# A change to a kernel

A Trainium2 kernel in raw Bass. Each change is traced through the code before it is run; then its result is given, and at the end why.

## The inputs

From the reference program:

~~~python
kernel_name = 'mk_recurrent_d1_jaxref_r8_d7aa6b'
~~~

The reference program's inputs, by name, type and shape:

~~~text
L0_attn_x: float32 [16, 512, 128]
L0_attn_conv_w: float32 [128, 1, 4]
L0_attn_conv_b: float32 [128]
L0_attn_W_r: float32 [128, 128]
L0_attn_b_r: float32 [128]
L0_attn_W_i: float32 [128, 128]
L0_attn_b_i: float32 [128]
L0_attn_log_a: float32 [128]
L0_attn_W_out: float32 [128, 128]
L0_attn_gamma: float32 [128]
L0_ffn_wqkv: float32 [2, 128, 1536]
L0_ffn_q_scale: float32 [2, 64]
L0_ffn_k_scale: float32 [2, 64]
L0_ffn_wo: float32 [2, 512, 128]
L0_ffn_ln_g: float32 [2, 128]
L0_ffn_ln_b: float32 [2, 128]
L0_ffn_w1: float32 [2, 128, 682]
L0_ffn_b1: float32 [2, 682]
L0_ffn_w2: float32 [2, 341, 128]
L0_ffn_b2: float32 [2, 128]
~~~

## The kernel

This version passes the check below. Parts that the changes do not touch are left out, as marked.

~~~python
from contextlib import ExitStack
import numpy as np
import concourse.bass as bass
from concourse import mybir
F32 = mybir.dt.float32
BF16 = mybir.dt.bfloat16
F32R = mybir.dt.float32r
ALU = mybir.AluOpType
ACT = mybir.ActivationFunctionType
AX = mybir.AxisListType.X
NB, L, D = 16, 512, 128
TPB = L // 128
NT = NB * TPB
# ... lines 14 to 23 left out
def program(nc, d, out):
    ctx = ExitStack()
    with ctx:
        def sb(name, shape, dt=F32):
            return ctx.enter_context(nc.sbuf_tensor(name, shape, dt))
        def sem(name):
            return ctx.enter_context(nc.semaphore(name))
        X = sb("X", [128, NB * L])
        A = sb("A", [128, NB * L])
        B = sb("B", [128, NB * L])
# ... lines 34 to 47 left out
        mv = sb("mv", [128, TPB, 2])
        rst = sb("rst", [128, TPB])
# ... lines 50 to 61 left out
        hsh = sb("hsh", [128, 2, L])
        side = sb("side", [128, 3, L])
        hT = sb("hT", [128, 2, 2, L], F32R)
        ps = ctx.enter_context(nc.psum_tensor("ps", [128, 8, 512], F32))
# ... lines 66 to 86 left out
        xr = [side[:, 0, :], side[:, 1, :]]
        xnb = side[:, 2, :]
        wk = [side[:, 0, :], side[:, 1, :]]
        wraw = B[:, 0:3 * INNER]
        qs0, qs1 = B[:, 2048:2304], oT[:, 2, 0:256]
# ... lines 92 to 94 left out
        w1 = norm[:, L:L + 2 * HID]
        w2 = norm[:, 128:L].rearrange("p (j d) -> p j d", j=3)
        xe = [oT[:, 0, :], oT[:, 1, :]]
        ge = [oT[:, 2, :], oT[:, 3, :]]
# ... lines 99 to 102 left out
        def seq(buf, b):
            return buf[:, b * L:(b + 1) * L]
        def tiles(buf):
            return buf.rearrange("p (t d) -> p t d", t=TPB)
        def heads(buf):
            return buf.rearrange("p (h e) -> p h e", e=DH)
# ... lines 109 to 117 stand in the diff
            sem(n_) for n_ in ("s_idf", "s_tab", "s_qks", "s_mask", "s_wts", "s_w1", "s_w2", "s_gam", "s_wq1", "s_hsh", "s_h2", "s_xa"))
        s_wq0 = [sem(f"s_wq0{c}") for c in range(3)]
        s_vlo = [sem(f"s_vlo{t}") for t in range(TPB)]
        s_vhi = [sem(f"s_vhi{t}") for t in range(TPB)]
        s_out = [sem("s_out0"), sem("s_out1")]
        s_qkv, s_vm, s_sim, s_tpq, s_tpk, s_tpp, s_av = (
            sem(n_) for n_ in ("s_qkv", "s_vm", "s_sim", "s_tpq", "s_tpk", "s_tpp", "s_av"))
        s_wo, s_mu, s_va, s_tx, s_mmo, s_ug, s_ua, s_y, s_gr, s_gi, s_te, s_b1 = (
# ... lines 126 to 138 stand in the diff
            sem(n_) for n_ in ("s_hxf", "s_xf", "s_cv", "s_xi", "s_a2n", "s_hs", "s_osum", "s_eg", "s_em", "s_eo"))
        s_zero, s_nmr, s_nrm, s_add, s_tn, s_pn, s_hi, s_h, s_hnlo, s_a2, s_in, s_hxlo = (
            sem(n_) for n_ in ("s_zero", "s_nmr", "s_nrm", "s_add", "s_tn", "s_pn", "s_hi", "s_h", "s_hnlo", "s_a2", "s_in", "s_hxlo"))
        def tensor(e):
            def mm(o, lhsT, rhs, start=True, stop=True):
                return e.matmul(o, lhsT, rhs, start=start, stop=stop, skip_group_check=True)
            def ln_turn(b, bank):
                e.wait_ge(s_nrm, b + 1)
                for t in range(TPB):
                    k = e.transpose(ps[:, bank, t * 128:(t + 1) * 128], xnb[:, t * 128:(t + 1) * 128], idf[:])
                k.then_inc(s_tx, 1)
            def product(o, b, t, n):
                for j, (p, q) in enumerate(THREE):
                    k = mm(o, hT[:, b % 2, p, t * 128:(t + 1) * 128], wqkv[:, q, n * 512:(n + 1) * 512], j == 0, j == 2)
                return k
            def qk_proj(l, i):
                b, t = divmod(i, TPB)
# ... lines 156 to 163 stand in the diff
                product(ps[:, 1, :], b, t, 1).then_inc(s_qkv, 1)
            def v_proj(l, i):
                n = l * NT + i
                b, t = divmod(i, TPB)
                if i == 0:
                    e.wait_ge(s_wlo, 4 * l + 3)
                if i >= 4:
                    e.wait_ge(s_o, n - 3)
                elif i:
                    e.wait_ge(s_v, n)
                product(ps[:, 7, :], b, t, 2).then_inc(s_vm, 1)
            def side_free(l, i):
                if i in (3, 4):
                    e.wait_ge(s_b1g, l + 1)
                if (b := hit(i, 5)) is not None:
                    e.wait_ge(s_xadd, 2 * (l * NB + b) + 1)
                elif (b := hit(i, 7)) is not None:
                    e.wait_ge(s_xadd, 2 * (l * NB + b) + 2)
                elif (b := hit(i, 8)) is not None:
                    e.wait_ge(s_hc, l * NB + b + 1)
                elif (b := hit(i, 10)) is not None:
                    e.wait_ge(s_rv, l * NB + b + 1)
                elif l and (b := hit(i, 6)) is not None:
                    e.wait_ge(s_osq, b + 1)
            def turn_p(l, i):
                n = l * NT + i
                e.wait_ge(s_qk, min(n + 2, l * NT + NT))
                e.wait_ge(s_kt, min(n + 2, l * NT + NT))
# ... lines 192 to 280 left out
            def up_gate(l, b, j):
                m, (o, n) = l * NB + b, CH[j]
                if b:
                    e.wait_ge(s_gl, 3 * (m - 1) + j + 1)
                elif j < 2:
                    e.wait_ge(s_e, 2 * (l + 1) * NT - 1 + j)
                else:
                    e.wait_ge(s_PT, (l + 1) * NT)
                three(l, b, 3 + j, HID + o, n).then_inc(s_ug, 1)
            def up_in(l, b, j):
# ... lines 291 to 293 left out
                elif j == 0:
                    e.wait_ge(s_wlo, 4 * (l + 1))
                    e.wait_ge(s_hnlo, m + 1)
                    e.wait_ge(s_t2, (l + 1) * NT)
# ... lines 298 to 305 left out
            def down(l, b):
                m = l * NB + b
                if b == 0:
                    e.wait_ge(s_w2lo, l + 1)
                if b:
                    e.wait_ge(s_xf, m)
                for j, (o, n) in enumerate(CH):
                    e.wait_ge(s_hxhi, 3 * m + j + 1)
# ... lines 314 to 319 left out
            def gates(b):
# ... lines 321 to 323 left out
                elif b == 2:
                    e.wait_ge(s_hc, NB)
                elif b == 3:
                    e.wait_ge(s_rv, NB)
                else:
                    e.wait_ge(s_ti, b)
                mm(ps[:, 7, :], wr[:, 0, :], cv[b % 2]).then_inc(s_gr, 1)
            def gates2(b):
                e.wait_ge(s_r, b + 1)
                mm(ps[:, 7, :], wr[:, 1, :], cv[b % 2]).then_inc(s_gi, 1)
            def end_turn(b):
                e.wait_ge(s_xf, NB + b + 1)
# ... lines 336 to 342 stand in the diff
                k.then_inc(s_te, 1)
            e.wait_ge(s_idf, 16)
            ln_turn(0, 2)
            qk_proj(0, 0)
            for l in range(DEPTH):
# ... lines 348 to 354 stand in the diff
                        side_free(l, i - 1)
                        rec_out(b, 2)
# ... lines 357 to 363 stand in the diff
                        extra = True
                    if 0 <= i - 4 < NT:
# ... lines 366 to 368 left out
                    if i == NT + 2:
                        up_in(l, 0, 0)
# ... lines 371 to 388 stand in the diff
                        e.wait_ge(s_o, l * NT + 4 * b + 2)
                        if l == 0 and b == 0:
                            e.wait_ge(s_wts, 32)
                            e.wait_ge(s_x, 3)
                        proj(l, b, 0, 2)
                    if (b := hit(i, 7)) is not None:
                        e.wait_ge(s_o, l * NT + 4 * b + 4)
                        proj(l, b, 1, 2)
                    if (b := hit(i, 8)) is not None:
# ... lines 398 to 404 stand in the diff
                            e.wait_ge(s_xf, NB)
# ... lines 406 to 411 stand in the diff
                        up(l, b)
                    if l == 0 and b < NB:
                        gates(b)
                    if b == 0:
                        up_in(l, 0, 2)
# ... lines 417 to 422 stand in the diff
                        gates2(b)
                    if b == 1:
                        if l == 0:
                            e.wait_ge(s_ti, 2)
                        mean(l, NB - 1, 7)
                    if b == 2:
                        if l == 0:
                            e.wait_ge(s_ti, 3)
# ... lines 431 to 433 left out
        def scalar(e):
            act = e.activation
            def ln_root(b):
                e.wait_ge(s_st, b + 1)
                act(rst[:], mv[:, :, 1], ACT.Ln, bias=eps_ln).then_inc(s_ln0, 1)
                e.wait_ge(s_ln0, b + 1)
                act(rst[:], rst[:], ACT.Exp, scale=-0.5).then_inc(s_ln, 1)
            def ln_keep(b, bank):
                e.wait_ge(s_tx, b + 1)
                act(seq(X, b), ps[:, bank, :], ACT.Copy).then_inc(s_x, 1)
            def rec_decay(b):
                act(seq(B, b), seq(B, b), ACT.Exp, scale=half, bias=half).then_inc(s_dec, 1)
            def rec_root2(b):
# ... lines 447 to 451 left out
            def rec_square(b, bank):
# ... lines 453 to 455 left out
                act(xnb, ps[:, bank, :], ACT.Square).then_inc(s_osq, 1)
# ... lines 457 to 461 left out
            def rec_scale(b):
                e.wait_ge(s_rms, 1)
                e.wait_ge(s_oa, b + 1)
                for t in range(TPB):
                    a = A[:, b * L + t * 128:b * L + (t + 1) * 128]
                    k = act(a, a, ACT.Copy, scale=ro[:, b, t:t + 1])
                k.then_inc(s_s, 1)
            def log_var(l, b, bank):
                m = l * NB + b
                e.wait_ge(s_va, m + 1)
                act(rsd[:], ps[:, bank, :], ACT.Ln, bias=eps_ln).then_inc(s_rv, 1)
            def root_var(l, b):
                m = l * NB + b
                e.wait_ge(s_rv, m + 1)
                act(rsd[:], rsd[:], ACT.Exp, scale=-0.5).then_inc(s_rs, 1)
            def square_hc(l, b):
# ... lines 478 to 481 left out
                act(rsd[:], sq[:], ACT.Square).then_inc(s_sqh, 1)
            def square(l, i):
                n = l * NT + i
                e.wait_ge(s_qkv, n + 1)
                if n:
                    e.wait_ge(s_ss, n)
                act(heads(sqk[:]), ps[:, 0:2, :].rearrange("p i (h e) -> p (i h) e", e=DH), ACT.Square).then_inc(s_sq, 1)
# ... lines 489 to 530 left out
            def keep_o(l, i):
# ... lines 532 to 537 left out
                act(oT[:, :, t * 128:(t + 1) * 128], ps[:, 7, :].rearrange("p (c q) -> p c q", c=4),
                    ACT.Copy).then_inc(s_o, 1)
            def split_hn(l, b):
# ... lines 541 to 544 left out
                act(hnr[:, b % 2, 0, :], seq(B, b), ACT.Copy).then_inc(s_hnhi, 1)
            def gelu(l, b, j):
# ... lines 547 to 552 left out
                act(gl[j][0:n, :], ps[0:n, 3 + j, :], ACT.Gelu, bias=b1g[0:n, 1, j:j + 1]).then_inc(s_gl, 1)
            def split_hx(l, b, j):
# ... lines 555 to 558 left out
                elif b > 1:
                    e.wait_ge(s_y, m - 1)
                act(hxr[0:n, b % 2, 0, j, :], hxf[0:n, j, :], ACT.Copy).then_inc(s_hxhi, 1)
            def conv(b):
                if b == 1:
                    e.wait_ge(s_wo, 2 * NB)
                elif b:
                    e.wait_ge(s_xi, b - 1)
                act(cv[b % 2], seq(A, b), ACT.Identity, scale=cw[3], bias=CB).then_inc(s_cv0, 1)
            def gates(b):
                e.wait_ge(s_gr, b + 1)
                e.wait_ge(s_hnlo, b + 1)
                act(seq(B, b), ps[:, 7, :], ACT.Tanh, scale=0.5, bias=hbr).then_inc(s_r, 1)
            def gates2(b):
# ... lines 573 to 575 left out
                act(ti[b % 2], ps[:, 7, :], ACT.Tanh, scale=0.5, bias=hbi).then_inc(s_ti, 1)
            def end_turn(b):
                e.wait_ge(s_te, b + 1)
# ... lines 579 to 593 stand in the diff
                    e.preload_act_table_set(ATTN)
                for i in range(NT + 4):
                    if 0 <= i - 1 < NT:
                        keep_v(l, i - 1)
                    if 0 <= i - 3 < NT:
# ... lines 599 to 605 stand in the diff
                    if 0 <= i - 4 < NT:
                        keep_o(l, i - 4)
                    if 0 < i - 1 < NT:
# ... lines 609 to 629 stand in the diff
                        if (b := hit(i, 6)) is not None:
# ... lines 631 to 642 stand in the diff
                        act(w2r[:, 0, :, :], w2, ACT.Copy).then_inc(s_w2hi, 1)
# ... lines 644 to 650 left out
                    if l == 0 and i == NT + 1:
                        e.wait_ge(s_tx, NB)
                        conv(0)
                    if l == 0 and i == 9:
                        e.wait_ge(s_dcy, 1)
                        act(ez, ax, ACT.Exp, scale=-1.0).then_inc(s_ez, 1)
                    if l == 0 and i == 10:
                        e.wait_ge(s_dcy, 2)
                        act(lnu, u, ACT.Ln).then_inc(s_lnu, 1)
# ... lines 660 to 662 left out
                for b in range(NB + 3):
# ... lines 664 to 672 left out
                    if b + 1 < NB:
# ... lines 674 to 681 stand in the diff
                    if l == 0 and 3 <= b < 6:
                        c = b - 3
                        e.wait_ge(s_wq1, 16 * (c + 1))
# ... lines 685 to 690 stand in the diff
                            for j in range(3):
# ... lines 692 to 704 left out
        def vector(e):
            def ts(o, a, s1, s2, op0, op1):
                return e.tensor_scalar(o, a, s1, s2, op0, op1)
            def ts1(o, a, s1, op0):
                return e.tensor_scalar(o, a, s1, None, op0)
            def set_decay(part):
                if part == 0:
                    e.wait_ge(s_mask, 48)
                    ts1(nx, LA, -1.0, ALU.mult).then_inc(s_dk, 1)
# ... lines 714 to 716 left out
                if part == 1:
                    e.wait_ge(s_ez, 1)
                    ts1(u, ez, 1.0, ALU.add).then_inc(s_dcy, 1)
                    e.wait_ge(s_dcy, 2)
                    e.reciprocal(ru, u)
                    ts1(dd, u, -1.0, ALU.add).then_inc(s_dk, 1)
                    e.wait_ge(s_dk, 2)
                    e.tensor_tensor(dd, ez, dd, ALU.subtract).then_inc(s_dk, 1)
                if part == 2:
                    e.wait_ge(s_lnu, 1)
                    e.wait_ge(s_dk, 3)
                    e.scalar_tensor_tensor(dd, dd, ru, lnu, ALU.mult, ALU.add).then_inc(s_dk, 1)
                    e.wait_ge(s_dk, 4)
                    e.tensor_tensor(dd, dd, mx, ALU.add).then_inc(s_dk, 1)
                    e.wait_ge(s_dk, 5)
                    ts1(half, dd, -4.0, ALU.mult)
                    ts1(hbr, BR, 0.5, ALU.mult)
                    ts1(hbi, BI, 0.5, ALU.mult)
            def ln_stats(b):
                xb = tiles(xr[b % 2])
                e.wait_ge(s_xin[b % 2], 16 * (b // 2 + 1))
                for t in range(TPB):
                    k = e.bn_stats(st[:, t, :], xb[:, t, :])
                k.then_inc(s_bn, 1)
                e.wait_ge(s_bn, b + 1)
                if b:
                    e.wait_ge(s_nrm, b)
# ... lines 744 to 749 stand in the diff
                e.tensor_tensor(wqkv[:, 1, n], x, wqkv[:, 0, n].bitcast(F32), ALU.subtract).then_inc(s_wlo, 1)
            def set_tables(l, qs):
                qv = qs.rearrange("p (i s e) -> p i s e", i=2, s=2)
                e.wait_ge(s_tab, 16 * (l + 1))
                e.wait_ge(s_qks, 96 * (l + 1))
                for i in range(2):
                    for s in range(2):
                        k = e.tensor_tensor(tabl[:, i, :, s, :], tabl[:, i, :, s, :],
                                            qv[:, i, s, :].unsqueeze(1).to_broadcast([128, TPB, DH]), ALU.mult)
                k.then_inc(s_tabm, 1)
            def rotate(l, i, part):
                n, t = l * NT + i, i % TPB
                qk = ps[:, 0:2, :].rearrange("p i (h e) -> p i h e", e=DH)
                o1 = tq[i % 2].rearrange("p (i h e) -> p i h e", i=2, e=DH)
# ... lines 764 to 769 stand in the diff
                        e.wait_ge(s_hxf, 3 * NB)
                    e.tensor_tensor(o1, qk, C, ALU.mult).then_inc(s_t2, 1)
# ... lines 772 to 778 stand in the diff
                        e.wait_ge(s_tabm, l + 1)
                e.tensor_tensor(o2[:, :, :, 32 * s:32 * s + 32], qk[:, :, :, 32 - 32 * s:64 - 32 * s],
                                S[:, :, 32 * s:32 * s + 32].unsqueeze(2).to_broadcast([128, 2, HEADS, 32]),
                                ALU.mult)
            def norm_sum(l, i):
                n = l * NT + i
                e.wait_ge(s_sq, n + 1)
                e.tensor_reduce(sums[:, :, 0], heads(sqk[:]), AX, ALU.add).then_inc(s_ss0, 1)
                e.wait_ge(s_ss0, n + 1)
                if n:
                    e.wait_ge(s_rr0, n)
                e.tensor_reduce(ss[:], sums[:], AX, ALU.max).then_inc(s_ss, 1)
            def row_max(l, i, s):
# ... lines 792 to 796 left out
                e.tensor_reduce(nm[:, 4 * s:4 * s + 4], S4, AX, ALU.max, negate=True).then_inc(s_nm, 1)
            def invert(l, i, s):
# ... lines 799 to 802 left out
                e.reciprocal(rden[:, 4 * s:4 * s + 4], den[:, 4 * s:4 * s + 4]).then_inc(s_rd, 1)
            def keep_k(l, i):
# ... lines 805 to 811 left out
                if t == 2:
                    e.wait_ge(s_kt, n)
                    e.tensor_copy(kT[:, :, 0:64], kT[:, :, 256:320])
                e.tensor_copy(kT[:, :, s0:s0 + 128], ps[:, 6, :].rearrange("p (c q) -> p c q", c=4)).then_inc(s_kt, 1)
# ... lines 816 to 834 left out
            def bias1(l):
# ... lines 836 to 841 left out
                e.tensor_tensor(b1g[0:85, :, 2:3], b1s[0:85, :, 2:3], given[0:85, :, 2:3], ALU.add).then_inc(s_b1g, 1)
            def rec_root(b):
                w = wk[b % 2]
                e.wait_ge(s_a2, b + 1)
                e.tensor_tensor(w, w, one.to_broadcast([128, L]), ALU.min).then_inc(s_a2n, 1)
            def rec_scan(b):
                a, r = seq(A, b), seq(B, b)
                e.wait_ge(s_in, b + 1)
                e.tensor_tensor_scan(a, r, a, 0.0, ALU.mult, ALU.add).then_inc(s_hs, 1)
            def rec_sum(b):
                e.wait_ge(s_osq, b + 1)
                e.tensor_reduce(ro[:, b, :], tiles(xnb), AX, ALU.add).then_inc(s_osum, 1)
            def rec_gamma(b, bank):
# ... lines 855 to 857 left out
                e.tensor_tensor(tiles(seq(A, b)), tiles(ps[:, bank, :]), gam[:].unsqueeze(1).to_broadcast([128, TPB, 128]),
                                ALU.mult).then_inc(s_oa, 1)
            def hidden(l, b, j):
# ... lines 861 to 864 left out
                e.wait_ge(s_gl, 3 * m + j + 1)
                if m % NB:
                    e.wait_ge(s_hxlo, 3 * (m - 1) + j + 1)
                e.scalar_tensor_tensor(hxf[0:n, j, :], ps[0:n, j, :], b1g[0:n, 0, j:j + 1], gl[j][0:n, :],
                                       ALU.add, ALU.mult).then_inc(s_hxf, 1)
            def down_add(l, b):
                x = seq(X, b)
                e.wait_ge(s_y, l * NB + b + 1)
                e.scalar_tensor_tensor(x, ps[:, 6, :], lcol(l, 2), x, ALU.add, ALU.add).then_inc(s_xf, 1)
            def conv(b):
                x, y = seq(A, b), cv[b % 2]
                for q, j in enumerate((2, 1, 0)):
                    if q:
                        e.wait_ge(s_cv, 3 * b + q)
                    else:
                        e.wait_ge(s_cv0, b + 1)
                    e.scalar_tensor_tensor(y[:, 3 - j:], x[:, :L - 3 + j], cw[j], y[:, 3 - j:], ALU.mult, ALU.add).then_inc(s_cv, 1)
            def gates2(b):
# ... lines 883 to 908 stand in the diff
                for i in range(NT + 4):
                    if 0 <= i - 3 < NT:
                        invert(l, i - 3, 0)
                    if (b := hit(i, 8)) is not None:
                        proj_add(l, b, 1, 2)
                    if l == 0:
                        if (b := hit(i, 6)) is not None:
                            proj_add(l, b, 0, 2)
                        if (b := hit(i, 9)) is not None:
                            centre(l, b, 2)
# ... lines 919 to 938 stand in the diff
                            rec_sum(b)
                        if (b := hit(i, 9)) is not None:
# ... lines 941 to 954 stand in the diff
                    if l and (b := hit(i, 5)) is not None:
                        proj_add(l, b, 0, 2)
                    if i < NT and (i or not l):
                        norm_sum(l, i)
# ... lines 959 to 971 stand in the diff
                        conv(0)
                    if l and i == NT + 3:
                        rec_sum(NB - 1)
                if l == 0:
                    e.wait_ge(s_gam, 16)
                    ts1(gam[:], gam[:], 0.5, ALU.mult).then_inc(s_gh, 1)
                proj_add(l, NB - 1, 1, 2)
                scale_hc(l, NB - 2)
                for b in range(NB + 3):
                    if b < NB:
                        for j in range(3):
                            hidden(l, b, j)
# ... lines 984 to 997 stand in the diff
                    if b == 1:
# ... lines 999 to 1003 left out
        def gpsimd(e):
            def tt(o, a, b_, op):
                return e.tensor_tensor(o, a, b_, op)
            def add_qk(l, i):
                n = l * NT + i
                r1 = tq[i % 2]
                e.wait_ge(s_t2, n + 1)
                tt(r1[:], r1[:], t2[:], ALU.add).then_inc(s_add, 1)
            def scale_qk(l, i):
# ... lines 1013 to 1016 left out
                tt(v, v, rr[:].unsqueeze(2).to_broadcast([128, 16, DH]), ALU.mult).then_inc(s_tn, 1)
            def normalise(l, i, s):
                n = l * NT + i
                g = slice(4 * s, 4 * s + 4)
                e.wait_ge(s_rd, 2 * n + s + 1)
                tt(P[:, g, :], P[:, g, :], rden[:, g].unsqueeze(2).to_broadcast([128, 4, 128]), ALU.mult).then_inc(s_pn, 1)
            def ln_apply(b):
# ... lines 1024 to 1047 stand in the diff
                e.wait_ge(s_dec, b + 1)
                if b == 0:
                    e.wait_ge(s_hxf, 3 * NB)
                elif b > 1:
                    e.wait_ge(s_in, b - 1)
                tt(w, r, r, ALU.mult).then_inc(s_a2, 1)
            def rec_input(b):
                a = seq(A, b)
                e.wait_ge(s_rt, b + 1)
                tt(a, a, wk[b % 2], ALU.mult).then_inc(s_in, 1)
            def split_hn(l, b):
                m = l * NB + b
                e.wait_ge(s_hnhi, m + 1)
                tt(hnr[:, b % 2, 1, :], seq(B, b), hnr[:, b % 2, 0, :].bitcast(F32), ALU.subtract).then_inc(s_hnlo, 1)
            def split_hx(l, b, j):
                m, n = l * NB + b, CH[j][1]
                e.wait_ge(s_hxhi, 3 * m + j + 1)
                tt(hxr[0:n, b % 2, 1, j, :], hxf[0:n, j, :], hxr[0:n, b % 2, 0, j, :].bitcast(F32),
                   ALU.subtract).then_inc(s_hxlo, 1)
            def no_tile():
                e.memset(kT[:, :, 0:64], 0.0)
                e.memset(Vs[0:64, 0, :], 0.0).then_inc(s_zero, 1)
# ... lines 1070 to 1096 stand in the diff
                    if 0 <= i - 1 < NT:
                        scale_qk(l, i - 1)
# ... lines 1099 to 1108 stand in the diff
                    if 0 <= b - 1 < NB:
                        for j in range(3):
# ... lines 1111 to 1113 left out
                    if l == 0 and b == 9:
                        shift_hi(1, 0)
                        shift_lo(1, 0)
        def sync(e):
            def load_x(b, buf, k):
                e.dma_start(tiles(buf), xd[b]).then_inc(s_xin[k], 16)
            def load_tables(l, qs):
                qv = qs.rearrange("p (i s e) -> p i s e", i=2, s=2)
                e.dma_start(tabl[:], d["tab"]).then_inc(s_tab, 16)
                for i, n in enumerate(("q_scale", "k_scale")):
                    e.dma_start(qv[:, i, 0, :], d[n][l].partition_broadcast(128)).then_inc(s_qks, 16)
                    e.dma_start(qv[:, i, 1, 0:32], d[n][l, 32:64].partition_broadcast(128)).then_inc(s_qks, 16)
                    e.dma_start(qv[:, i, 1, 32:64], d[n][l, 0:32].partition_broadcast(128)).then_inc(s_qks, 16)
# ... lines 1127 to 1130 left out
            def shift_rows(o, x, landed):
                e.dma_start(o[0:64, :], x[0:64, :]).then_inc(landed, 16)
                e.dma_start(o[64:128, 1:L], x[64:128, 0:L - 1]).then_inc(landed, 16)
            def shift_h(l, b):
                m = l * NB + b
                if l == 0:
# ... lines 1137 to 1147 stand in the diff
                    e.dma_start(seq(A, b), seq(X, b)).then_inc(s_xa, 16)
            def shift_h2(l, b):
                m = l * NB + b
                e.wait_ge(s_xadd, 2 * m + 2)
                if b == 0:
                    e.wait_ge(s_w2lo, l + 1)
# ... lines 1154 to 1156 left out
                shift_rows(h2, seq(X, b), s_h2)
            def shift_v(l, i):
                n, t = l * NT + i, i % TPB
                m = n // TPB
# ... lines 1161 to 1166 left out
                    e.dma_start(Vs[0:64, t, :], Vn[64:128, t - 1, :]).then_inc(s_vlo[t], 16)
                e.dma_start(Vs[64:128, t, :], Vn[0:64, t, :]).then_inc(s_vhi[t], 16)
# ... lines 1169 to 1179 stand in the diff
                e.dma_start(t_[:], d[n]).then_inc(s_wts, 16)
# ... lines 1181 to 1200 stand in the diff
                    for c in range(3):
                        if c:
                            e.wait_ge(s_wlo, 4 + c)
                        e.dma_start(oT[:, 2, :], d["wqkv"][:, 1, c * 512:(c + 1) * 512]).then_inc(s_wq1, 16)
                    e.wait_ge(s_wlo, 7)
                    load_tables(1, qs1)
                    for b in range(2):
                        shift_h(1, b)
# ... lines 1209 to 1211 left out
                else:
                    e.wait_ge(s_wo, 4 * NB)
                    for b in range(2):
                        load_x(b, xe[b], b)
                    for b in range(NB):
                        e.wait_ge(s_eo, b + 1)
                        e.dma_start(od[b], tiles(ge[b % 2])).then_inc(s_out[b % 2], 16)
                        if b + 2 < NB:
                            load_x(b + 2, xe[b % 2], b % 2)
# ... lines 1221 to 1238 left out
def constants():
# ... lines 1240 to 1257 left out
    first = ok & (k >= 64)
# ... lines 1259 to 1294 left out
~~~

## The check

Each version is built for the chip and then run in the instruction-level simulator with its race detector on. The run must end, and the outputs must be finite and agree with the reference within bounds. A version can fail by a data race, a semaphore race, a deadlock, NaN or inf, wrong values, a read of memory that it has not written, or a refusal by the build. The simulator fills memory that was never written with NaN and refuses most reads of bytes that still belong to an earlier tile. The race detector takes semaphore waits and drains, with what follows from them, as order. Queue order serves between TensorE's matmuls and transposes, except in the row-tile case below; on another engine it does not order a compute instruction's write after an earlier compute instruction's read, whatever the distance. It also counts as data races, when nothing orders them, two engines on one PSUM bank and 32-partition quadrant, reads included; two matmuls from different row tiles of one tiling mode into one bank and quadrant; and two Pool instructions in which different Q7 cores both read or both write the same 16 partitions, the cores being counted from each operand's start partition. A wait on an engine's compute instruction covers its earlier compute instructions. Most reads of SBUF or PSUM bytes last written under another tensor's name are refused, padding included.

## Change 1, to the kernel above

~~~diff
--- before.py
+++ after.py
@@ -109,9 +109,10 @@
         def hit(i, first):
             b, r = divmod(i - first, 4)
             return b if r == 0 and 0 <= b < NB else None
-        def due(i, first, start):
+        def due(i, first, ramp):
             b = hit(i, first)
-            return ([0] if i == start else []) + ([b] if b else [])
+            return [c for c in ramp if ramp[c] == i] + ([b] if b is not None and b not in ramp else [])
+        STATS, ROOT, NORM, TURN, SHIFT = {1: 0, 2: 2}, {1: 1, 2: 3}, {1: 1, 2: 4}, {1: 2, 2: 6}, {1: 3, 2: 7}
         HALF = (slice(0, 64), 0), (slice(64, 128), 1)
         s_xin = [sem("s_xin0"), sem("s_xin1")]
         s_idf, s_tab, s_qks, s_mask, s_wts, s_w1, s_w2, s_gam, s_wq1, s_hsh, s_h2, s_xa = (
@@ -126,13 +127,13 @@
             sem(n_) for n_ in ("s_wo", "s_mu", "s_va", "s_tx", "s_mmo", "s_ug", "s_ua", "s_y", "s_gr", "s_gi", "s_te", "s_b1"))
         s_sq, s_rr0, s_rr, s_PT, s_v, s_qk, s_o, s_e = (
             sem(n_) for n_ in ("s_sq", "s_rr0", "s_rr", "s_PT", "s_v", "s_qk", "s_o", "s_e"))
-        s_x, s_sqh, s_rv, s_rs, s_ln0, s_ln, s_ez, s_lnu, s_whi, s_hnhi, s_gl, s_r, s_ti, s_w2hi, s_hxhi, s_cv0 = (
+        s_x, s_sqh, s_rv, s_rs, s_ln0, s_ln, s_ez, s_lnu, s_whi, s_hnhi, s_gl, s_r, s_ti, s_w2hi, s_hxhi, s_cv0, s_h0hi = (
             sem(n_) for n_ in ("s_x", "s_sqh", "s_rv", "s_rs", "s_ln0", "s_ln", "s_ez", "s_lnu", "s_whi",
-                               "s_hnhi", "s_gl", "s_r", "s_ti", "s_w2hi", "s_hxhi", "s_cv0"))
+                               "s_hnhi", "s_gl", "s_r", "s_ti", "s_w2hi", "s_hxhi", "s_cv0", "s_h0hi"))
         s_dec, s_rt0, s_rt, s_osq, s_rms0, s_rms, s_s, s_th = (
             sem(n_) for n_ in ("s_dec", "s_rt0", "s_rt", "s_osq", "s_rms0", "s_rms", "s_s", "s_th"))
-        s_cst, s_tabm, s_t2, s_ss0, s_ss, s_nm, s_rd, s_kt, s_wlo, s_w2lo = (
-            sem(n_) for n_ in ("s_cst", "s_tabm", "s_t2", "s_ss0", "s_ss", "s_nm", "s_rd", "s_kt", "s_wlo", "s_w2lo"))
+        s_cst, s_tabm, s_t2, s_ss0, s_ss, s_nm, s_rd, s_kt, s_wlo, s_w2lo, s_h0 = (
+            sem(n_) for n_ in ("s_cst", "s_tabm", "s_t2", "s_ss0", "s_ss", "s_nm", "s_rd", "s_kt", "s_wlo", "s_w2lo", "s_h0"))
         s_bn, s_st, s_dcy, s_dk, s_xadd, s_hc, s_hn, s_b1g, s_gh, s_oa = (
             sem(n_) for n_ in ("s_bn", "s_st", "s_dcy", "s_dk", "s_xadd", "s_hc", "s_hn", "s_b1g", "s_gh", "s_oa"))
         s_hxf, s_xf, s_cv, s_xi, s_a2n, s_hs, s_osum, s_eg, s_em, s_eo = (
@@ -156,8 +157,10 @@
                 n = l * NT + i
                 if i == 0:
                     e.wait_ge(s_wlo, 4 * l + 2)
-                if t == 0:
-                    e.wait_ge(s_h, l * NB + b + 1)
+                if n == 0:
+                    e.wait_ge(s_h0, 2)
+                elif t == 0:
+                    e.wait_ge(s_h, l * NB + b)
                 if n:
                     e.wait_ge(s_t2, n)
                 product(ps[:, 0, :], b, t, 0)
@@ -336,7 +339,7 @@
                 if b == 0:
                     e.wait_ge(s_rv, 2 * NB)
                 else:
-                    e.wait_ge(s_eg, b)
+                    e.wait_ge(s_eo, b)
                 x = seq(X, b)
                 for t in range(TPB):
                     k = e.transpose(ps[:, 7, t * 128:(t + 1) * 128], x[:, t * 128:(t + 1) * 128], idf[:])
@@ -348,7 +351,7 @@
                 if l:
                     e.wait_ge(s_ti, NB)
                 for i in range(NT + 4):
-                    if 0 < i < NT:
+                    if l < i < NT:
                         qk_proj(l, i)
                     extra = False
                     if l and (b := hit(i, 6)) is not None:
@@ -357,7 +360,7 @@
                         extra = True
                     if 0 < i - 2 < NT:
                         turn_qk(l, i - 2)
-                    if l == 0 and (b := hit(i, -4)) is not None:
+                    for b in due(i, -4, {0: -1, **TURN}) if l == 0 else ():
                         e.wait_ge(s_x, b)
                         side_free(l, i - 1)
                         ln_turn(b, 2)
@@ -371,18 +374,16 @@
                         up_in(l, 0, 1)
                     if 0 <= i - 3 < NT:
                         turn_p(l, i - 3)
-                    if i == NT + 2:
-                        up_gate(l, 0, 0)
-                        up_gate(l, 0, 1)
                     if i == NT + 3:
-                        up_gate(l, 0, 2)
-                    if i == 2:
+                        for j in range(3):
+                            up_gate(l, 0, j)
+                    if i == 3:
                         bias1(l)
                     if i >= 5:
                         if not extra:
                             side_free(l, i - 1)
                         elif l == 0:
-                            e.wait_ge(s_x, hit(i, -4) + 1)
+                            e.wait_ge(s_x, hit(i, -4) + 1 if i > 7 else 3)
                         elif hit(i, 10) is not None:
                             e.wait_ge(s_osq, hit(i, 6) + 1)
                     if (b := hit(i, 5)) is not None:
@@ -398,7 +399,7 @@
                         mean(l, b, 2)
                     if (b := hit(i, 10)) is not None:
                         var(l, b, 2)
-                    if i < NT:
+                    if i < NT and (i != 1 or l == 0):
                         v_proj(l, i)
                     if i == 1:
                         if l:
@@ -406,6 +407,8 @@
                             e.wait_ge(s_gl, 3 * NB)
                             e.wait_ge(s_hxf, 3 * NB)
                         turn_qk(l, 0)
+                        if l:
+                            v_proj(l, 1)
                         sims(l, 0)
                 for b in range(NB + 3):
                     if 0 < b < NB:
@@ -417,6 +420,8 @@
                     if l == 0 and b == NB - 1:
                         e.wait_ge(s_hxf, 3 * NB - 1)
                         qk_proj(1, 0)
+                    if l == 0 and b == NB:
+                        qk_proj(1, 1)
                     if 0 <= b - 1 < NB:
                         down(l, b - 1)
                     if l == 0 and b < NB:
@@ -579,15 +584,20 @@
                 if b > 1:
                     e.wait_ge(s_out[b % 2], 16 * (b // 2))
                 act(ge[b % 2], ps[:, 7, :], ACT.Tanh, scale=0.5).then_inc(s_th, 1)
+            def first_shift():
+                act(hT[64:128, 0, :, 0:1], hsh[64:128, :, 0:1], ACT.Copy).then_inc(s_h0hi, 1)
+                e.wait_ge(s_tx, 1)
+                act(hT[0:64, 0, 0, :], ps[0:64, 2, :], ACT.Copy).then_inc(s_h0hi, 1)
+                act(hT[64:128, 0, 0, 1:L], ps[64:128, 2, 0:L - 1], ACT.Copy).then_inc(s_h0hi, 1)
             e.preload_act_table_set(ATTN)
             e.wait_ge(s_cst, 1)
             ln_root(0)
             for c in range(3):
                 if c == 2:
-                    ln_keep(0, 2)
+                    first_shift()
                 e.wait_ge(s_wq0[c], 16)
                 act(wqkv[:, 0, c * 512:(c + 1) * 512], wraw[:, c * 512:(c + 1) * 512], ACT.Copy).then_inc(s_whi, 1)
-            ln_root(1)
+            ln_keep(0, 2)
             square(0, 0)
             for l in range(DEPTH):
                 if l:
@@ -599,7 +609,7 @@
                         exps(l, i - 3, 1)
                     if 0 < i - 2 < NT:
                         keep_q(l, i - 2)
-                    if 0 < i < NT:
+                    if l < i < NT:
                         square(l, i)
                     if (b := hit(i, 11)) is not None:
                         log_var(l, b, 2)
@@ -609,21 +619,23 @@
                         norm_rt(l, i - 1)
                     if i == 0:
                         norm_rt(l, 0)
+                        if l:
+                            square(l, 1)
                     if l == 0:
                         if (b := hit(i, 11)) is not None:
                             root_var(l, b)
-                        if (b := hit(i, -4)) is not None:
+                        for b in due(i, -4, {0: -1, **TURN}):
                             ln_keep(b, 2)
                         if (b := hit(i, 10)) is not None:
                             square_hc(l, b)
-                        if (b := hit(i, -6)) is not None and b > 1:
+                        for b in due(i, -6, {0: -1, **ROOT}):
                             ln_root(b)
                     else:
-                        for b in due(i, -4, 0):
+                        for b in due(i, -4, {0: 1, 1: 2}):
                             rec_decay(b)
                         if (b := hit(i, 12)) is not None:
                             root_var(l, b)
-                        for b in due(i, 1, 2):
+                        for b in due(i, 1, {0: 3}):
                             rec_root2(b)
                         if (b := hit(i, 9)) is not None:
                             square_hc(l, b)
@@ -631,12 +643,12 @@
                             rec_square(b, 2)
                     if i == 1:
                         keep_q(l, 0)
-                    if i == 3:
+                    if i == 5:
                         e.wait_ge(s_w1, 16 * (l + 1))
                         if l == 0:
                             e.wait_ge(s_mask, 48)
                         act(w1r[:, 0, :], w1, ACT.Copy, scale=lcol(l, 0)).then_inc(s_whi, 1)
-                    if i == 5:
+                    if i == 6:
                         e.wait_ge(s_w2, 16 * (l + 1))
                         if l:
                             e.wait_ge(s_y, NB)
@@ -674,8 +686,6 @@
                         split_hn(l, b + 1)
                     if b < NB:
                         gelu(l, b, 2)
-                    if l == 0 and b + 1 < NB:
-                        conv(b + 1)
                     if l and b == NB - 1:
                         for j in range(3):
                             split_hx(l, b, j)
@@ -685,6 +695,8 @@
                         act(wqkv[:, 0, c * 512:(c + 1) * 512], oT[:, 2, :], ACT.Copy).then_inc(s_whi, 1)
                     if l == 0 and b < NB:
                         gates(b)
+                        if b + 1 < NB:
+                            conv(b + 1)
                         if b == NB - 1:
                             e.wait_ge(s_ua, 3 * NB)
                             square(1, 0)
@@ -744,6 +756,18 @@
                 for t in range(TPB):
                     k = e.bn_aggr(mv[:, t, :], st[:, t, :])
                 k.then_inc(s_st, 1)
+            def first_norm():
+                e.wait_ge(s_ln, 1)
+                for t in range(TPB):
+                    k = ts(xnb[:, t * 128:(t + 1) * 128], tiles(xr[0])[:, t, :], mv[:, t, 0:1], rst[:, t:t + 1],
+                           ALU.subtract, ALU.mult)
+                k.then_inc(s_nrm, 1)
+            def first_rest():
+                e.wait_ge(s_h0hi, 2)
+                e.tensor_tensor(hT[0:64, 0, 1, :], ps[0:64, 2, :], hT[0:64, 0, 0, :].bitcast(F32), ALU.subtract).then_inc(s_h0, 1)
+                e.wait_ge(s_h0hi, 3)
+                e.tensor_tensor(hT[64:128, 0, 1, 1:L], ps[64:128, 2, 0:L - 1], hT[64:128, 0, 0, 1:L].bitcast(F32),
+                                ALU.subtract).then_inc(s_h0, 1)
             def split_wqkv(l, c, x):
                 n = slice(c * 512, (c + 1) * 512)
                 e.wait_ge(s_whi, 4 * l + c + 1)
@@ -764,6 +788,7 @@
                 o2 = t2.rearrange("p (i h e) -> p i h e", i=2, e=DH)
                 if part == 2:
                     C = tabl[:, :, t, 0, :].unsqueeze(2).to_broadcast([128, 2, HEADS, DH])
+                    e.wait_ge(s_sq, n + 1)
                     if n > 1:
                         e.wait_ge(s_tpk, n - 1)
                     if n == NT:
@@ -772,7 +797,7 @@
                     return
                 S, s = tabl[:, :, t, 1, :], part
                 if s == 0:
-                    e.wait_ge(s_sq, n + 1)
+                    e.wait_ge(s_qkv, n + 1)
                     if n:
                         e.wait_ge(s_add, n)
                     if i == 0:
@@ -883,26 +908,27 @@
                 e.wait_ge(s_ti, b + 1)
                 e.scalar_tensor_tensor(seq(A, b), ti[b % 2], 1.0, cv[b % 2], ALU.add, ALU.mult).then_inc(s_xi, 1)
             def end_out(b):
-                g = ge[b % 2]
+                g, y = ge[b % 2], ps[:, 7, :]
                 e.wait_ge(s_th, b + 1)
-                e.scalar_tensor_tensor(g, g, 1.0, ps[:, 7, :], ALU.add, ALU.mult).then_inc(s_eg, 1)
+                e.scalar_tensor_tensor(y, g, 1.0, y, ALU.add, ALU.mult).then_inc(s_eg, 1)
                 e.wait_ge(s_eg, b + 1)
                 e.wait_ge(s_s, b + 1)
-                e.tensor_tensor(g, g, seq(A, b), ALU.mult).then_inc(s_em, 1)
+                e.tensor_tensor(y, y, seq(A, b), ALU.mult).then_inc(s_em, 1)
                 e.wait_ge(s_em, b + 1)
                 e.wait_ge(s_xin[b % 2], 16 * (NB // 2 + b // 2 + 1))
-                e.tensor_tensor(g, g, xe[b % 2], ALU.add).then_inc(s_eo, 1)
+                e.tensor_tensor(g, y, xe[b % 2], ALU.add).then_inc(s_eo, 1)
             for i, v in enumerate((1.0, LN_EPS, RMS_EPS, 8 * LN2, -LN2, 1.0 / D)):
                 e.memset(cst[:, i:i + 1], v)
             e.memset(sums[:, :, 1], 1e-24)
             e.memset(h2[64:128, 0:1], 0.0)
             e.memset(hsh[64:128, :, 0:1], 0.0).then_inc(s_cst, 1)
             ln_stats(0)
+            first_norm()
             for c in range(2):
                 split_wqkv(0, c, wraw[:, c * 512:(c + 1) * 512])
+            first_rest()
+            set_tables(0, qs0)
             split_wqkv(0, 2, wraw[:, 1024:1536])
-            set_tables(0, qs0)
-            ln_stats(1)
             for p in range(3):
                 rotate(0, 0, p)
             for l in range(DEPTH):
@@ -919,20 +945,20 @@
                     else:
                         if (b := hit(i, 13)) is not None:
                             scale_hc(l, b)
-                        for b in due(i, -2, 2):
+                        for b in due(i, -2, {0: 3, 1: 4}):
                             rec_root(b)
                     if 0 < i - 2 < NT:
                         keep_k(l, i - 2)
                     if i == 1:
                         keep_k(l, 0)
-                    if i == 3:
+                    if i == 4:
                         bias1(l)
                     if 0 <= i - 3 < NT:
                         invert(l, i - 3, 1)
                     if l == 0:
                         if (b := hit(i, 12)) is not None:
                             scale_hc(l, b)
-                        if (b := hit(i, -7)) is not None and b > 1:
+                        for b in due(i, -7, {0: -1, 1: -1, 2: -1}):
                             ln_stats(b)
                     else:
                         if (b := hit(i, 8)) is not None:
@@ -941,14 +967,14 @@
                             centre(l, b, 2)
                         if (b := hit(i, 6)) is not None:
                             rec_gamma(b, 2)
-                        for b in due(i, 3, 4):
+                        for b in due(i, 3, {0: 5}):
                             rec_scan(b)
-                    if 0 < i < NT:
+                    if l < i < NT:
                         rotate(l, i, 0)
                         rotate(l, i, 1)
                     if 0 < i - 2 < NT:
                         row_max(l, i - 2, 0)
-                    if 0 < i < NT:
+                    if l < i < NT:
                         rotate(l, i, 2)
                     if 0 < i - 2 < NT:
                         row_max(l, i - 2, 1)
@@ -959,13 +985,16 @@
                     if i == 1:
                         row_max(l, 0, 0)
                         row_max(l, 0, 1)
+                    if l == 0:
+                        for b in [c for c in STATS if STATS[c] == i]:
+                            ln_stats(b)
                     if l == 0 and 9 <= i < 12:
                         set_decay(i - 9)
-                    if i == 4:
+                    if i == 6:
                         e.wait_ge(s_whi, 4 * l + 4)
                         e.scalar_tensor_tensor(w1r[:, 1, :], w1, lcol(l, 0), w1r[:, 0, :].bitcast(F32),
                                                ALU.mult, ALU.subtract).then_inc(s_wlo, 1)
-                    if i == 6:
+                    if i == 7:
                         e.wait_ge(s_w2hi, l + 1)
                         e.tensor_tensor(w2r[:, 1, :, :], w2, w2r[:, 0, :, :].bitcast(F32), ALU.subtract).then_inc(s_w2lo, 1)
                     if l == 0 and i == NT + 2:
@@ -984,14 +1013,19 @@
                         if l == 0 and b == NB - 1:
                             for p in range(3):
                                 rotate(1, 0, p)
+                            down_add(0, NB - 2)
                             norm_sum(1, 0)
+                            rotate(1, 1, 0)
+                            rotate(1, 1, 1)
+                            down_add(0, NB - 1)
+                            rotate(1, 1, 2)
                         if l == 0 and b + 1 < NB:
                             conv(b + 1)
                     if l == 0 and 3 <= b < 6:
                         split_wqkv(1, b - 3, oT[:, 2, :])
                     if l == 0 and b == 6:
                         set_tables(1, qs1)
-                    if 0 <= b - 1 < NB:
+                    if 0 <= b - 1 < (NB if l else NB - 2):
                         down_add(l, b - 1)
                     if l == 0 and b < NB:
                         gates2(b)
@@ -1024,24 +1058,23 @@
                 xb = tiles(xr[b % 2])
                 e.wait_ge(s_ln, b + 1)
                 tt(nmr[:], mv[:, :, 0], rst[:], ALU.mult).then_inc(s_nmr, 1)
-                e.wait_ge(s_nmr, 2 * b + 1)
+                e.wait_ge(s_nmr, 2 * b - 1)
                 e.tensor_scalar(nmr[:], nmr[:], -1.0, None, ALU.mult).then_inc(s_nmr, 1)
-                e.wait_ge(s_nmr, 2 * b + 2)
-                if b:
-                    e.wait_ge(s_tx, b)
+                e.wait_ge(s_nmr, 2 * b)
+                e.wait_ge(s_tx, b)
                 for t in range(TPB):
                     k = e.tensor_scalar(xnb[:, t * 128:(t + 1) * 128], xb[:, t, :], rst[:, t:t + 1], nmr[:, t:t + 1],
                                         ALU.mult, ALU.add)
                 k.then_inc(s_nrm, 1)
             def shift_hi(l, b):
                 m = l * NB + b
-                e.wait_ge(s_hsh, 32 * (m + 1))
+                e.wait_ge(s_hsh, 32 * m)
                 if m > 1:
                     e.wait_ge(s_vm, 4 * m - 4)
                 e.tensor_scalar(hT[:, b % 2, 0, :], hsh[:, b % 2, :], 1.0, 0.0, ALU.mult, ALU.add).then_inc(s_hi, 1)
             def shift_lo(l, b):
                 m = l * NB + b
-                e.wait_ge(s_hi, m + 1)
+                e.wait_ge(s_hi, m)
                 tt(hT[:, b % 2, 1, :], hsh[:, b % 2, :], hT[:, b % 2, 0, :].bitcast(F32), ALU.subtract).then_inc(s_h, 1)
             def rec_a2(b):
                 w, r = wk[b % 2], seq(B, b)
@@ -1070,27 +1103,23 @@
             for l in range(DEPTH):
                 if l == 0:
                     no_tile()
-                    ln_apply(0)
-                    shift_hi(0, 0)
-                    shift_lo(0, 0)
-                    ln_apply(1)
                 for i in range(NT + 4):
                     if 0 <= i - 3 < NT:
                         normalise(l, i - 3, 0)
-                    if l and (b := hit(i, 2)) is not None:
+                    for b in due(i, 2, {0: 4}) if l else ():
                         rec_input(b)
                     if 0 <= i - 3 < NT:
                         normalise(l, i - 3, 1)
                     if l == 0:
-                        if (b := hit(i, -5)) is not None and b > 1:
+                        for b in due(i, -5, {0: -1, 1: -1, 2: NORM[2]}):
                             ln_apply(b)
-                        if (b := hit(i, -3)) is not None:
+                        for b in due(i, -3, {0: -1, **SHIFT}):
                             shift_hi(l, b)
                             shift_lo(l, b)
                     else:
                         if (b := hit(i, -4)) is not None:
                             shift_hi(l, b)
-                        if (b := hit(i, -3)) is not None and b > 1:
+                        for b in due(i, -3, {0: -1, 1: 3}):
                             rec_a2(b)
                         if (b := hit(i, -1)) is not None:
                             shift_lo(l, b)
@@ -1099,10 +1128,12 @@
                     if l and i == 1:
                         e.wait_ge(s_y, NB)
                         no_tile()
-                        rec_a2(0)
-                        rec_a2(1)
                     if i < NT:
                         add_qk(l, i)
+                    if l and i == 1:
+                        rec_a2(0)
+                    if l == 0 and i == NORM[1]:
+                        ln_apply(1)
                     if i == NT + 1:
                         split_hn(l, 0)
                 for b in range(NB + 3):
@@ -1137,11 +1168,12 @@
                     e.wait_ge(s_x, b + 1)
                 else:
                     e.wait_ge(s_xf, b + 1)
+                if m > 1:
+                    e.wait_ge(s_hsh, 32 * (m - 1))
+                if m > 2:
+                    e.wait_ge(s_h, m - 2)
                 if m:
-                    e.wait_ge(s_hsh, 32 * m)
-                if m > 1:
-                    e.wait_ge(s_h, m - 1)
-                shift_rows(hsh[:, b % 2, :], seq(X, b), s_hsh)
+                    shift_rows(hsh[:, b % 2, :], seq(X, b), s_hsh)
                 if l == 0:
                     if b:
                         e.wait_ge(s_xa, 16 * b)
@@ -1169,11 +1201,10 @@
             load_x(0, xr[0], 0)
             e.dma_start(idf[:], d["idf"]).then_inc(s_idf, 16)
             for c in range(3):
+                if c == 2:
+                    load_tables(0, qs0)
                 e.dma_start(wraw[:, c * 512:(c + 1) * 512], d["wqkv"][:, 0, c * 512:(c + 1) * 512]).then_inc(s_wq0[c], 16)
-            load_tables(0, qs0)
             load_x(1, xr[1], 1)
-            e.wait_ge(s_cst, 1)
-            shift_h(0, 0)
             for t_, n in ((idb, "idb"), (mask, "mask"), (cols, "cols")):
                 e.dma_start(t_[:], d[n]).then_inc(s_mask, 16)
             for t_, n in ((wo, "wo"), (wr, "wr")):
@@ -1181,20 +1212,20 @@
             load_w1(0)
             load_w2(0)
             e.dma_start(gam[:], d["gamma"].partition_broadcast(128)).then_inc(s_gam, 16)
-            for b in range(2):
-                e.wait_ge(s_nrm, b + 1)
-                load_x(b + 2, xr[b], b)
+            e.wait_ge(s_nrm, 1)
+            load_x(2, xr[0], 0)
+            shift_h(0, 0)
             for l in range(DEPTH):
                 for i in range(NT + 4):
                     if 0 <= i - 1 < NT:
                         shift_v(l, i - 1)
                     if (b := hit(i, 8)) is not None:
                         shift_h2(l, b)
-                    if (b := hit(i, -6 if l else -4)) is not None and b > l:
+                    for b in due(i, -6, {0: -1, 1: -1}) if l else due(i, -4, {0: -1, **TURN}):
                         shift_h(l, b)
-                    if l == 0 and (b := hit(i, -4)) is not None and 1 < b < NB - 2:
-                        e.wait_ge(s_nrm, b + 1)
-                        load_x(b + 2, xr[b % 2], b % 2)
+                        if l == 0 and b < NB - 2:
+                            e.wait_ge(s_nrm, b + 1)
+                            load_x(b + 2, xr[b % 2], b % 2)
                 shift_h2(l, NB - 1)
                 if l == 0:
                     e.wait_ge(s_wo, 2 * NB)
~~~

### Trace

1. The hunks, in order.
- `due` takes a ramp dictionary; the tables STATS, ROOT, NORM, TURN and SHIFT are added.
- New semaphores `s_h0hi` (scalar) and `s_h0` (vector).
- `qk_proj`: n == 0 waits `s_h0` 2; later sequences wait `s_h` one lower.
- `end_turn` waits `s_eo` in place of `s_eg` (bank 7).
- Tensor loop: tile 1 of layer 1 is projected in the layer 0 tail; `up_gate`, `bias1`, `v_proj` and the LN turns move.
- Scalar: `first_shift` is new, reading `hsh` and bank 2 and writing `hT[.., 0, ..]`; `ln_keep(0, 2)` moves after the third weight copy; `square(1, 1)`, `conv` and the ramps move.
- Vector: `first_norm` and `first_rest` are new (`xnb`, bank 2, `hT`); `rotate` swaps which part waits `s_sq` and which waits `s_qkv`; `end_out` works in bank 7; tail order changes.
- Gpsimd: `ln_apply(0)` and shift 0 are gone; `s_nmr`, `s_hsh` and `s_hi` counts drop by one unit.
- Sync: no row shift for m = 0; loads are reordered.

2. Does the start-up complete? Vector runs `ln_stats(0)` (`s_st` = 1). Scalar runs `ln_root(0)` (`s_ln` = 1). `first_norm` waits `s_ln` 1, writes `xnb`, and makes `s_nrm` 1. Tensor runs `ln_turn(0, 2)` on `s_nrm` 1 and makes `s_tx` 1. Scalar copies weight chunks 0 and 1, then enters `first_shift`, which waits `s_tx` 1. `split_wqkv` 0 and 1 need `s_whi` 1 and 2, which precede that wait. `first_rest` needs `s_h0hi` 2 and 3; `qk_proj(0, 0)` needs `s_wlo` 2 and `s_h0` 2. No cycle appears here.

3. Is every byte of `hT[:, 0]` written before `qk_proj(0, 0)` reads it? `act(hT[64:128, 0, :, 0:1], hsh[64:128, :, 0:1], ...)` covers column 0 of both high and low parts, and the zeros there stand behind `e.wait_ge(s_cst, 1)`. The other acts fill high rows 0 to 63 fully and 64 to 127 from column 1; `first_rest` does the same for low. Its `s_h0hi` waits cover the earlier column write. Coverage is complete.

4. Who reads PSUM bank 2 during start-up? Scalar's second `first_shift` act reads `ps[0:64, 2, :]` (quadrants 0 and 1), and its third reads `ps[64:128, 2, 0:L - 1]` (quadrants 2 and 3). Vector's first subtraction waits `s_h0hi` 2 and reads quadrants 0 and 1; it may overlap scalar's third act, but in other quadrants. Its second waits `s_h0hi` 3. Within these two helpers the quadrants are kept apart.

5. What follows on scalar? After `first_shift` come `e.wait_ge(s_wq0[c], 16)` with c = 2, the copy of chunk 2, and `ln_keep(0, 2)`: `e.wait_ge(s_tx, b + 1)` then `act(seq(X, b), ps[:, bank, :], ACT.Copy)`. That act reads bank 2 in all four quadrants. Does anything order it after vector's two bank 2 reads? `s_tx` 1 was reached before both. `s_wq0[2]` comes from a sync load issued after `load_tables(0, qs0)`, with no printed wait on vector. No `s_h0` wait stands on scalar; only tensor has one. In the other direction, `first_rest` waits `s_h0hi` 3, which precedes `ln_keep`, not its completion. So VectorE reading `ps[64:128, 2, ...]` and ScalarE reading `ps[:, 2, :]` are unordered on quadrants 2 and 3, and the first subtraction is likewise unordered with it on 0 and 1. The Trainium skill's page on PSUM says that ScalarE-read with VectorE-read on one bank and quadrant collides too. The check counts reads included.

6. Does `rotate` keep its exclusion from `square`? Before, part 0 waited `s_sq` n + 1, so VectorE read banks 0 and 1 after ScalarE had finished. Now part 0 waits `e.wait_ge(s_qkv, n + 1)`, and only part 2 waits `s_sq`. `square(l, i)` waits the same `s_qkv` n + 1 and `s_ss` n, then reads `ps[:, 0:2, :]`. With n = 0: tensor's bank 1 product makes `s_qkv` 1; scalar's `square(0, 0)` and vector's `rotate(0, 0, 0)` are both released. Parts 0 and 1 read halves of both banks on all 128 partitions while the square reads all of both.

7. Could another chain separate them? Vector reaches `rotate(0, 0, 0)` after `split_wqkv(0, 2, ...)`, which waits `s_whi` 3; that scalar copy is before `ln_keep` and `square`, so it says nothing about the square's end. Scalar waits on no vector semaphore past part 1 before the square: for n = 0 even the `s_ss` wait is absent. For a middle tile, n = 5, `square` waits `s_ss` 5, raised by `norm_sum(0, 4)`, which does not follow `rotate(0, 5, 0)`. The same holds for n = 65, where part 0 waits `s_qkv` 66 and the square of tile 1 sits in layer 1's i = 0. The overlap therefore recurs on nearly every tile.

8. Do the shared counts hold? `s_nrm` takes its first increment from vector and the rest from Pool: `ln_apply(1)` waits `s_tx` 1, which follows `s_nrm` 1, so the producers are ordered. `s_nmr` is 1 and 2 after b = 1, matching 2b - 1 and 2b. `s_hsh` is 32 after m = 1, matching `32 * m`. `s_h` is 1 after b = 1, matching `l * NB + b`. These close.

9. Does the layer 0 tail deadlock? At b = 15 vector's `rotate(1, 0, *)` needs `qk_proj(1, 0)` and `square(1, 0)`; tensor issues the former before `down(14)`, which needs only `s_xf` 14. `rotate(1, 1, 0)` needs `s_qkv` 66 from tensor at b = 16 and `s_add` 65 from Pool's layer 1, i = 0. `down_add(0, 15)` needs `down(15)`, right after `qk_proj(1, 1)`. `rotate(1, 1, 2)` needs `s_sq` 66, reached after `norm_sum(1, 0)`. No cycle shows in the printed lines; lines left out of the tails are not judged.

10. `end_out` reads bank 7 once with SBUF operands otherwise, and writes it in fp32. `end_turn` now waits `s_eo` b, behind the last read of the bank; `s_th` orders it after the tanh. This is legal and ordered.

11. Weighing: start-up runs, and the values would be right with ordered accesses. Two PSUM conflicts stand. The earlier in program order is `ln_keep(0, 2)` against `first_rest` on bank 2; next, and on almost every tile, `rotate` parts 0 and 1 against `square` on banks 0 and 1. Neither needs a rare schedule to be unordered. The forecast is a data race, in the form of a PSUM bank conflict between ScalarE and VectorE.

Verdict before the run: it fails with a data race (chance of passing: 4 in 100).

### Result

The version failed with a data race.

~~~text
PsumBankConflict: PSUM bank conflict (core 0): DVE READ(ps) and the earlier Activation READ(ps) both use PSUM bank 2, partitions 0-31, and nothing orders them: the earlier instruction is Activation instruction #9 and engine DVE is only synchronized with Activation instructions through #6.
Prior Instruction I-12121 : ACT Activation wait:S[s_tx]>=1 out=[dt.float32@X_set:[[8192, 128], [1, 512]]] in=[dt.float32@ps_set+1024:[[4096, 128], [1, 512]], 0, 1, 0] func=ActivationFunctionType.Copy  update:S[s_x]++1
Current Instruction I-17977 : DVE TensorTensor wait:S[s_h0hi]>=2 out=[dt.float32r@hT_set+512:[[2048, 64], [1, 512]]] in=[dt.float32@ps_set+1024:[[4096, 64], [1, 512]], dt.float32@hT_set:[[2048, 64], [1, 512]]] op=AluOpType.subtract  update:S[s_h0]++1
~~~

## Trying a fix

Step 5 found it: Activation #9 is `ln_keep(0, 2)`, and the DVE subtraction waiting `s_h0hi` 2 covers only Activation #6, both on bank 2. Scalar must wait `s_h0` 2. Step 6's conflict needs `s_sq`; tensor's `s_x` 3 at i = 5 precedes `TURN[2]` = 6.

~~~diff
--- before.py
+++ after.py
@@ -391,5 +391,5 @@
                         if l == 0 and b == 0:
                             e.wait_ge(s_wts, 32)
-                            e.wait_ge(s_x, 3)
+                            e.wait_ge(s_x, 2)
                         proj(l, b, 0, 2)
                     if (b := hit(i, 7)) is not None:
@@ -598,4 +598,5 @@
                 e.wait_ge(s_wq0[c], 16)
                 act(wqkv[:, 0, c * 512:(c + 1) * 512], wraw[:, c * 512:(c + 1) * 512], ACT.Copy).then_inc(s_whi, 1)
+            e.wait_ge(s_h0, 2)
             ln_keep(0, 2)
             square(0, 0)
@@ -798,5 +799,5 @@
                 S, s = tabl[:, :, t, 1, :], part
                 if s == 0:
-                    e.wait_ge(s_qkv, n + 1)
+                    e.wait_ge(s_sq, n + 1)
                     if n:
                         e.wait_ge(s_add, n)
~~~

`s_h0` 2 depends on scalar work before `ln_keep`, and `s_sq` 66 on `norm_sum(1, 0)`, which precedes `rotate(1, 1, 0)`, so neither wait closes a printed cycle. At i = 5 two keeps suffice; the third needs the turn at i = 6, so waiting for 3 would deadlock. The remaining risk is a left-out wait, in `bias1` or the tails, that no longer fits the moved LN turns or delays `down_add(0, 15)`. Chance of passing: 73 in 100.

The patched version passed the check.

The pass confirms that the three edits together leave no reported conflict or deadlock in the simulator; no edit ran alone, and the patched version was not run on a chip. The patch cures the faults. It gives up the change's overlap of `rotate` parts 0 and 1 with `square`, and the first `ln_keep` now waits for both subtractions. Part 2's `e.wait_ge(s_sq, n + 1)` has become redundant and could go.

## Why change 1 failed

The deciding rule, that two engines on one bank and quadrant conflict unless ordered, reads included, comes from the check. Before the change `ln_keep(0, 2)` had no VectorE reader of its bank beside it: Pool made the split from `hsh`. `rotate` part 0 waited for the square's `s_sq`.

The deadlock has a rule of its own: a wait must not ask for a count whose producer depends on a later instruction of the waiting engine. The third `s_x` needs `ln_turn(2, 2)`, which tensor issues only after that wait. Before the change the turn came at i = 4.

The results on a chip can be wrong too: the Trainium skill's PSUM page measured ScalarE-read with VectorE-read on one bank and quadrant as a collision that mostly returns wrong data. Whether these two overlap in time on a chip is not run.

The trace in hindsight. Step 5 decided it, with the right pair and the right missing wait. Step 9 is false in "needs only `s_xf` 14": `down` also has `e.wait_ge(s_hxhi, 3 * m + j + 1)`, so 43, 44 and 45 for m = 14. Step 10 is false in "reads bank 7 once": `end_out` reads it in three instructions, one PSUM input each. Step 1's "swaps" is false: `rotate` had no `s_qkv` wait before the change. Step 9's absence of a cycle in the tail rests partly on left-out lines; the patched version ran to its end with an earlier, stricter `s_sq` wait there, which bears it out.

Step 11's "start-up runs, and the values would be right with ordered accesses" misses the deadlock in the printed lines: at i = 5 of layer 0 tensor waits `e.wait_ge(s_x, 3)` before `proj`. The failing run stopped before it, and the patched version waits `s_x` 2 there. The second fault of steps 6 and 7, `rotate` against `square`, was not reported by any run; the code supports it, and the patched version lacks it, since part 0 again waits `s_sq` n + 1.

To carry over. When a change gives a second engine a read of a PSUM bank, check that engine against every access, read or write, to the same bank and quadrant by other engines, earlier and later, and ask for an order in one direction, by a wait or by what follows from other waits, even where both only read. When a change moves a producer later in a loop, recheck every wait that counts it.
